# A change to a kernel

A Trainium2 kernel in Tile. Each change is traced through the code before it is run; then its result is given, and at the end why.

## The inputs

From the reference program:

~~~python
kernel_name = 'mk_adj_preln_d4_adj_256_d86bb6'
~~~

The reference program's inputs, by name, type and shape:

~~~text
x: float32 [128, 64, 256]
adj: float32 [64, 64]
L0_gnn_W1: float32 [512, 256]
L0_gnn_b1: float32 [512]
L0_gnn_g1: float32 [512]
L0_gnn_be1: float32 [512]
L0_gnn_W2: float32 [256, 512]
L0_gnn_b2: float32 [256]
L0_gnn_g2: float32 [256]
L0_gnn_be2: float32 [256]
L1_gnn_Wg0: float32 [256, 256]
L1_gnn_bg0: float32 [256]
L1_gnn_Wg1: float32 [256, 256]
L1_gnn_bg1: float32 [256]
L1_gnn_Wih: float32 [4, 1024, 256]
L1_gnn_Whh: float32 [4, 1024, 256]
L1_gnn_bih: float32 [4, 1024]
L1_gnn_bhh: float32 [4, 1024]
L2_gnn_Wqkv: float32 [256, 768]
L2_gnn_Wo: float32 [256, 256]
L3_gnn_W: float32 [256, 768]
~~~

## The kernel

This version passes the check below. Parts that the changes do not touch are left out, as marked.

~~~python
from contextlib import ExitStack
import concourse.bass as bass
import concourse.tile as tile
from concourse import mybir
from concourse.masks import make_identity
from concourse._compat import with_exitstack
F32 = mybir.dt.float32
AF = mybir.ActivationFunctionType
OP = mybir.AluOpType
AX = mybir.AxisListType
P = 128
EPS = 1e-5
# ... lines 13 to 36 left out
):
    nc = tc.nc
    B, T, D = x.shape
    H0 = w1t.shape[1]
    KD = D // P
# ... lines 42 to 44 left out
    SKIP = wih_t.shape[0]
    HEADS = 4
    HD = D // HEADS
    CH = 512
    NJ = CH // P
    NB = CH // T
    NCH = B * T // CH
    SUP = 2
    Q = P // 32
    assert 2 * T == P and D == 2 * P and HD * 2 == P and NCH % SUP == 0
# ... lines 55 to 57 left out
    res = ctx.enter_context(tc.tile_pool(name="res", bufs=1))
    small = ctx.enter_context(tc.tile_pool(name="small", bufs=4))
    def pool(name, bufs, side="left"):
        stack = ExitStack()
        return stack.enter_context(tc.tile_pool(name=name, bufs=bufs, side=side,
                                                reuse_waits="tile")), stack.close
    psum = []
    def banks_of(stage, **tags):
        if psum:
            psum.pop()[2]()
        stack = ExitStack()
        psum.append((stack.enter_context(tc.tile_pool(name=stage, bufs=1, space=bass.MemoryType.PSUM,
                                                      reuse_waits="tile")), tags, stack.close))
    def bank(name, tag="ps"):
        return psum[0][0].tile([P, CH], F32, tag=tag, name=name, bufs=psum[0][1][tag])
# ... lines 73 to 77 left out
    def rsqrt(dst, src, eps):
        nc.gpsimd.tensor_scalar(dst, src, eps, None, op0=OP.add)
        nc.gpsimd.tensor_tensor(dst, dst, mhalf[:, : dst.shape[1]], OP.pow)
# ... lines 81 to 89 left out
    def degrees(setup, others):
# ... lines 91 to 96 left out
        rsqrt(dinv, deg, 1.0)
        return dinv
    def normalized(setup, an, dinv):
        rows = setup.tile([P, P], F32, name="rows")
        nc.vector.tensor_scalar(rows, an, dinv, None, op0=OP.mult)
        pt = bank("pt_ahat")
        nc.tensor.transpose(pt[:, :P], rows, ident)
        return pt
    def masks(setup):
        causal = setup.tile([P, P], F32, name="causal")
        nc.gpsimd.affine_select(
            out=causal, in_=adj_bd, pattern=[[-1, P]], compare_op=OP.is_ge, fill=NEG, base=0,
            channel_multiplier=1,
        )
        for e in range(2):
            r = slice(e * T, (e + 1) * T)
            nc.vector.tensor_copy(mask2[r, :], causal[r, r])
            for i in range(2):
                nc.vector.tensor_scalar(mask3[r, i * T : (i + 1) * T], adj_bd[r, r], 0.0, NEG,
                                        op0=OP.is_equal, op1=OP.mult)
    def keep_busy(n, name):
        ps = bank(f"idle_{name}")
        for i in range(n):
            nc.tensor.transpose(ps[:, :P], ident, ident)
    def ln_stats(src, name, tiles=range(NJ)):
        n = len(tiles)
        st = small.tile([P, n, 6], F32, tag=f"ln_st{n}", name=f"st_{name}")
        mv = small.tile([P, n, 2], F32, tag=f"ln_mv{n}", name=f"mv_{name}")
        for i, j in enumerate(tiles):
            nc.vector.bn_stats(st[:, i, :], src[:, j, :])
            nc.vector.bn_aggr(mv[:, i, :], st[:, i, :])
        rstd = small.tile([P, n], F32, tag=f"ln_rstd{n}", name=f"rstd_{name}")
        rsqrt(rstd, mv[:, :, 1], EPS)
        return mv, rstd
    def ln_moments(src, name, tiles):
        n = len(tiles)
        st = small.tile([P, n, 6], F32, tag=f"ln_st{n}", name=f"st_{name}")
        mv = small.tile([P, n, 2], F32, tag=f"ln_mv{n}", name=f"mv_{name}")
        for i, j in enumerate(tiles):
            nc.vector.bn_stats(st[:, i, :], src[:, j, :])
            nc.vector.bn_aggr(mv[:, i, :], st[:, i, :])
            yield
        rstd = small.tile([P, n], F32, tag=f"ln_rstd{n}", name=f"rstd_{name}")
        rsqrt(rstd, mv[:, :, 1], EPS)
        yield mv, rstd
    def ln_apply(dst, src, mv, rstd, name, tiles=range(NJ), by_pool=False):
        n = len(tiles)
        nmr = small.tile([P, n], F32, tag=f"ln_nmr{n}", name=f"nmr_{name}")
        if by_pool:
            nc.gpsimd.tensor_tensor(nmr, mv[:, :, 0], rstd, OP.mult)
            nc.gpsimd.tensor_scalar(nmr, nmr, -1.0, None, op0=OP.mult)
        else:
            nc.vector.scalar_tensor_tensor(nmr, mv[:, :, 0], -1.0, rstd, op0=OP.mult, op1=OP.mult)
# ... lines 150 to 159 stand in the diff
            if j % 2:
                yield
    def half(r):
        return slice(r * T, (r + 1) * T)
    def aggregate(src, mat, name):
        banks = [bank(f"agg{e}_{name}").rearrange("p (k j t) -> p k j t", j=NJ, t=T) for e in range(2)]
        for j in range(NJ):
            for k in range(KD):
                for i in range(2):
                    for e in range(2):
                        f = slice(k * P + i * T, k * P + (i + 1) * T)
                        nc.tensor.matmul(banks[e][half(i), k, j, :], src[half(e), j, f],
                                         mat[half(e), half(e)], start=True, stop=True)
        return [ps.rearrange("p k j t -> p (k j) t") for ps in banks]
    def to_channels(dst, src, name):
        for k in range(KD):
            ps = bank(f"tc{k}_{name}")
            pv = ps.rearrange("p (a r h n) -> p h r a n", a=Q, r=2, h=2)
            for j in range(NJ):
                nc.tensor.transpose(pv[:, j // 2, j % 2], src[:, j, k * P : (k + 1) * P], ident)
            if k % 2 == 0:
                nc.vector.tensor_copy(dst[:, k, :], ps)
            else:
                nc.scalar.copy(dst[:, k, :], ps)
    def to_tokens(src, name):
        banks = [bank(f"at{h}_{name}") for h in range(NJ // 2)]
        for j in range(NJ):
            for k in range(KD):
                f = j % 2 * D + k * P
                nc.tensor.transpose(banks[j // 2][:, f : f + P], src(k, j), ident)
        return banks
    dram = ctx.enter_context(tc.tile_pool(name="dram", bufs=4, space=bass.MemoryType.DRAM))
    def put(mid, name, tag="far", bufs=12):
        far = dram.tile([P, Q, CH * KD // Q], F32, tag=tag, name=f"far_{name}", bufs=bufs)
        nc.sync.dma_start(far, mid)
        return far
    def get(dst, far):
        src = far.rearrange("(a t) b n -> b t a n", a=Q)
        for b in range(Q):
            nc.sync.dma_start(dst[b * 32 : (b + 1) * 32], src[b])
    def reorder(dst, far, pairs):
        for i in range(2):
            for e in range(2):
                q = 2 * i + e if pairs else 2 * e + i
                v = far.rearrange("(x y n) (z r) d -> x y n z (r d)", x=2, y=2, r=2)
                v = v.rearrange("e h n t d -> e t n h d") if pairs else v.rearrange(
# ... lines 206 to 214 left out
    def add_squares(dst, base, src):
        for h in range(2):
# ... lines 217 to 219 left out
            nc.vector.tensor_add(part(dst), part(base), src[:, q].rearrange("p q (n c) -> p q n c", c=32))
    def bn_steps(stats, bn, pool, name, biased):
        n = stats.shape[1]
        mv = pool.tile([P, n, 2], F32, name=f"mv_{name}")
        sc = pool.tile([P, n], F32, name=f"sc_{name}")
        sh = pool.tile([P, n], F32, name=f"sh_{name}")
        for m in range(n):
            one = slice(m, m + 1)
            nc.vector.bn_aggr(mv[:, m, :], stats[:, m, :, :].rearrange("p c s -> p (c s)"))
            rsqrt(sc[:, one], mv[:, m, 1:2], EPS)
            yield
            if not biased:
                nc.vector.tensor_add(mv[:, m, 0:1], mv[:, m, 0:1], bn[:, 0, one])
            nc.vector.tensor_mul(sc[:, one], sc[:, one], bn[:, 1, one])
            nc.vector.tensor_mul(sh[:, one], mv[:, m, 0:1], sc[:, one])
            nc.vector.tensor_sub(sh[:, one], bn[:, 2, one], sh[:, one])
            if not biased:
                nc.vector.scalar_tensor_tensor(sh[:, one], bn[:, 0, one], sc[:, one], sh[:, one],
                                               op0=OP.mult, op1=OP.add)
            yield sc, sh
# ... lines 240 to 257 left out
    z1, z1whole, h1, hs, aggs = {}, {}, {}, {}, {}
# ... lines 259 to 266 left out
    def shift0(c, late):
        for mv, rstd in late:
            nmr = small.tile([P, NJ], F32, tag=f"ln_nmr{NJ}", name=f"nmr_a{c}")
            nc.gpsimd.tensor_tensor(nmr, mv[:, :, 0], rstd, OP.mult)
            nc.gpsimd.tensor_scalar(nmr, nmr, -1.0, None, op0=OP.mult)
            shifts[c] = rstd, nmr
    def apply0(c, *tiles):
        if c >= NCH:
            return
        if c not in hs:
            hs[c] = l0.tile([P, NJ, D], F32, tag="h", name=f"h_{c}")
        rstd, nmr = shifts[c]
        for j in tiles:
            nc.scalar.activation(hs[c][:, j, :], xts[c][:, j, :], AF.Relu, bias=nmr[:, j : j + 1],
                                 scale=rstd[:, j : j + 1])
    def aggregate0(c, by_both=True):
        aggs[c] = l0.tile([P, KD, CH], F32, tag="agg", name=f"agg_{c}")
        dst = aggs[c].rearrange("p k (j e t) -> p e (k j) t", e=2, t=T)
        for e, ps in enumerate(aggregate(hs.pop(c), ahat_t, f"a{c}")):
# ... lines 286 to 294 left out
    def stats1(c, *ms):
        for m in ms:
            nc.vector.bn_stats(st1[:, m, c, :], z1[c][m])
# ... lines 298 to 349 left out
    def stats2(c, m):
        nc.vector.bn_stats(st2[:, m, c, :], z2[c][:, m, :])
    def new_h1(c):
        h1[c] = l0b.tile([P, KH, CH], F32, tag="h1", name=f"h1_{c}")
    class Seven2:
# ... lines 355 to 387 left out
        def stats(self, m):
            nc.vector.bn_stats(st2[:, m, self.c, :], z2[self.c][:, m, :])
    with tc.manual_schedule(engines={mybir.EngineType.PE, mybir.EngineType.DVE,
# ... lines 391 to 402 left out
        for c in range(2):
            hs[c] = l0.tile([P, NJ, D], F32, tag="h", name=f"h_{c}")
        nc.sync.dma_start(bn1_sb, bn1)
        others = setup.tile([P, P], F32, name="others")
        nc.vector.tensor_scalar(others, ident, -1.0, 1.0, op0=OP.mult, op1=OP.add)
# ... lines 408 to 410 left out
        stats = [ln_stats(xts[0], "a00", parts[0])]
# ... lines 412 to 418 left out
        stats.append(next(late))
        ln_apply(hs[0], xts[0], *stats[0], "a00", parts[0])
        nc.vector.tensor_scalar(ahat_t, pt[:, :P], dinv, None, op0=OP.mult)
        ln_apply(hs[0], xts[0], *stats[1], "a01", parts[1])
        stats = [ln_stats(xts[1], "a10", parts[0])]
        aggregate0(0)
        stats.append(ln_stats(xts[1], "a11", parts[1]))
        for i in range(2):
            ln_apply(hs[1], xts[1], *stats[i], f"a1{i}", parts[i])
        keep_busy(8, "c")
        load0(2)
        third = ln_stats(xts[2], "a2")
        agg = aggs.pop(0)
        new_z1(0)
        for m in range(KH):
            if 2 * m == KH:
                aggregate0(1)
                hs[2] = l0.tile([P, NJ, D], F32, tag="h", name="h_2")
                ln_apply(hs[2], xts[2], *third, "a2")
# ... lines 438 to 456 left out
    with tc.manual_schedule(engines={mybir.EngineType.PE, mybir.EngineType.DVE,
# ... lines 458 to 462 left out
        for _ in range(NJ):
# ... lines 464 to 483 left out
        more = sums_of(w2_sums, w2_sb.rearrange("p (i k) (m f) -> p i m k f", i=2, m=KD))
        for c in range(2, NCH - 1):
# ... lines 486 to 517 left out
            if c > 6 and more:
                more.pop(0)()
# ... lines 520 to 554 left out
    with tc.manual_schedule(engines={mybir.EngineType.PE}):
# ... lines 556 to 602 left out
        def weight_sums(p, q):
            w = stage.tile([P, 16, P], F32, tag="ws", name=f"ws_{p}_{q}", bufs=2)
            for i, src in enumerate((wih_t, whh_t)):
                nc.sync.dma_start(
                    w[:, 8 * i : 8 * i + 4, :].rearrange("p (k c) f -> p k (c f)", k=KD),
                    src[p - 1].rearrange("(k p) f -> p k f", p=P)[:, :, q * D : (q + 1) * D])
# ... lines 609 to 614 left out
            for at, n, src in ((0, 1, 0), (1, 7, 2), (8, 6, 10)):
                nc.sync.dma_start(far[:, at : at + n], w[:, src : src + n])
# ... lines 617 to 620 left out
    with tc.manual_schedule(engines={mybir.EngineType.PE, mybir.EngineType.DVE,
# ... lines 622 to 624 left out
        for c in range(2, NCH - 1):
# ... lines 626 to 645 left out
            if z:
                z.stats(0)
# ... lines 648 to 662 left out
            if z:
                z.stats(1)
# ... lines 665 to 684 left out
        a.stats(0)
# ... lines 686 to 688 left out
        a.stats(1)
    tc.no_sync_barrier()
    with tc.manual_schedule(engines={mybir.EngineType.PE}):
        c = NCH - 1
        banks = product2([c], False)
        for m in range(KD):
            nc.vector.bn_stats(st2[:, m, c, :], banks[c, m])
# ... lines 696 to 702 left out
    xs = {}
    w1, close_w1 = pool("w1", 1)
    l1, close_l1 = pool("l1", 2)
    l1r, close_l1r = pool("l1r", 2, "right")
# ... lines 707 to 715 left out
    def load_single():
        rest = l1.tile([P, KD, CH], F32, tag="cell", name="wih1_rest", bufs=1)[:, 0, : 3 * P]
# ... lines 718 to 729 left out
    coming = [(p, q) for _ in range(NCH // SUP) for p in range(2, SKIP + 1) for q in GATES]
    wsets = {}
    def load_sets(n):
        for _ in range(min(n, len(coming))):
# ... lines 734 to 737 left out
    def scaled(y, c, m):
# ... lines 739 to 742 left out
        else:
            nc.vector.tensor_scalar(y[:, m, :], z2[c][:, m, :], sc2[:, one], sh2[:, one],
                                    op0=OP.mult, op1=OP.add)
    def conv_tile(c):
        t = l1.tile([P, KD * CH], F32, tag="cv", name=f"cv_{c}", bufs=2)
# ... lines 748 to 772 left out
    def to_hT(c, e, ps):
        hT = hTs[c // SUP].rearrange("p k (t i j e) -> p i e k j t", i=SUP, j=NJ, e=2)[:, c % SUP]
        for k in range(KD):
            nc.scalar.activation(hT[:, e, k], ps.rearrange("p (k j) t -> p k j t", k=KD)[:, k], AF.Relu)
    def first_convolutions(c):
        xt = early[:, c].rearrange("p k n -> p (k n)").rearrange("p (j d) -> p j d", d=D)
        nc.sync.dma_start(xt, xr[c])
        y, h = conv_tile(c)
        for m in range(KD):
            scaled(y, c, m)
        banks = to_tokens(lambda k, j: y[:, k, j * P : (j + 1) * P], f"b{c}")
        yield
        xs[c] = res.tile([P, NJ, D], F32, tag=f"r{c}", name=f"xs_{c}")
        parts, stats = [range(2 * i, 2 * i + 2) for i in range(2)], []
        for i, ps in enumerate(banks):
            t = slice(2 * i, 2 * i + 2)
            nc.vector.tensor_add(xs[c][:, t, :], xt[:, t, :], ps.rearrange("p (j d) -> p j d", d=D))
            stats.append(ln_stats(xs[c], f"b{c}{i}", parts[i]))
            if not i:
                yield
        for i, part in enumerate(parts):
            ln_apply(h, xs[c], *stats[i], f"b{c}{i}", part)
            yield
        for e, ps in enumerate(aggregate(h, adjt_bd, f"b{c}")):
            if e:
                nc.scalar.copy(by_batch(y)[:, e], ps)
            else:
                nc.vector.tensor_copy(by_batch(y)[:, e], ps)
        yield
        v = early[:, SUP + c]
        bounded(v, product_v(c, y))
        yield
        biased(h, product_u(c, v))
        yield
        for e, ps in enumerate(aggregate(h, adjt_bd, f"c{c}")):
            to_hT(c, e, ps)
        yield
    def convolutions(c):
        y, h = conv_tile(c)
        for m in range(KD):
            scaled(y, c, m)
        yield
        mid = res.tile([P, Q, CH * KD // Q], F32, tag=f"r{c}", name=f"ym_{c}")
        for k in range(KD):
            nc.vector.transpose(
                mid.rearrange("p b (j k c) -> p k j b c", j=NJ, k=KD)[:, k],
                y[:, k, :].rearrange("p (j b t) -> p j b t", b=Q, t=32))
        far = put(mid, f"y{c}")
        dst = y.rearrange("p k (q n) -> p (k q) n", q=2)
        get(dst, far)
        xs[c] = res.tile([P, NJ, D], F32, tag=f"r{c}", name=f"xs_{c}")
        nc.sync.dma_start(xs[c], xr[c])
# ... lines 825 to 832 stand in the diff
        for e, ps in enumerate(banks):
            nc.vector.tensor_copy(by_batch(y)[:, e], ps)
        yield
        banks = product_v(c, y)
        yield
        bounded(y, banks)
        yield
        banks = product_u(c, y)
        yield
        biased(h, banks)
        yield
        banks = aggregate(h, adjt_bd, f"c{c}")
        yield
        for e, ps in enumerate(banks):
            to_hT(c, e, ps)
            yield
    BLOCKS = {1: (0, 7), 2: (1, 8), 3: (6, 13), 4: (2, 9), 5: (3, 10), 6: (4, 11), 7: (5, 12)}
    def columns_x(p, hv):
        nw, nb = hv.shape[2] // p, hv.shape[3]
        odd = nw % 2
        inner = nb // 2 if odd else nb
        def tokens(k, s, j):
            v = hv[:, k, s : s + (nw - 1) * p + 1 : p, :]
            if odd:
                return v[:, :, j * inner : (j + 1) * inner]
            return v[:, j * nw // 2 : (j + 1) * nw // 2, :]
        return nw, nb, inner, tokens
    def operands_x(p, hv, name, s):
        nw, nb, inner, tokens = columns_x(p, hv)
        m = nw * nb // 2
        t = l1.tile([P, 2 * CH], F32, tag="xd", name=f"xd_{name}_{s}", bufs=3)
        t = [t[:, i * m : (i + 1) * m].rearrange("p (a b) -> p a b", b=inner) for i in range(4)]
        b = {(k, j): tokens(k, s, j) for k in range(KD) for j in range(2)}
        for f in differences(nc.gpsimd, t, b[0, 0], b[0, 1], b[1, 0], b[1, 1]):
            f()
        return {5: t[0], 6: t[1], 7: t[2], 4: t[3], 1: b[0, 0], 2: b[1, 0], 3: b[1, 1]}
    def lstm(p, hv, name, follows, ox, ending):
        nw, nb, inner, tokens = columns_x(p, hv)
        n = nb * nw
        m = n // 2
        bs = bias[:, p - 1, :]
        odd = nw % 2
        def cols(s):
            return slice(s, s + (nw - 1) * p + 1, p)
        def folded(t):
            return t.rearrange("p (a b) -> p a b", b=inner)
        def columns_of(t):
            return t.rearrange("p (j a b) -> p j a b", j=2, b=inner)
        def natural(t):
# ... lines 882 to 891 stand in the diff
            nc.scalar.activation(gate(q, c, part), src, AF.Tanh if q == 2 else AF.Sigmoid,
                                 bias=bs[:, q * KD + c : q * KD + c + 1])
        halves = [slice(0, m), slice(m, n)]
        every = slice(0, n)
        def new_state(s, c, part, engine=nc.vector):
            if s < p - 1:
                nc.vector.tensor_mul(hn[:, c, part], gate(3, c, part), gate(2, c, part))
            elif part == every:
                nc.vector.tensor_mul(natural(hv[:, c, cols(s), :]), columns_of(gate(3, c)),
                                     columns_of(gate(2, c)))
            else:
                j = halves.index(part)
                engine.tensor_tensor(tokens(c, s, j), folded(gate(3, c, part)),
                                     folded(gate(2, c, part)), OP.mult)
        b = {(k, j): hn[:, k, halves[j]] for k in range(KD) for j in range(2)}
        dh = differences(nc.vector, [hd[:, i, :m] for i in range(4)], b[0, 0], b[0, 1], b[1, 0], b[1, 1])
        oh = {i: folded(a) for i, a in {1: b[0, 0], 2: b[1, 0], 3: b[1, 1], 4: hd[:, 3, :m],
                                        5: hd[:, 0, :m], 6: hd[:, 1, :m], 7: hd[:, 2, :m]}.items()}
        class First:
            def __init__(self, q, tags):
                self.q, self.ps = q, [bank(f"{t}{q}_{name}_{i}", t) for i, t in enumerate(tags)]
            def psum(self, kind):
                return self.ps[kind in (5, 3)][:, m:n] if kind in (2, 3) else self.ps[kind in (5, 3)][:, :m]
            def product(self, kind):
                nc.tensor.matmul(folded(self.psum(kind)), wsets[p, self.q][:, BLOCKS[kind][0], :], ox[0][kind],
                                 start=kind in (1, 5), stop=True, skip_group_check=True)
            def copy(self, c, j, kind):
                nc.scalar.copy(gate(self.q, c, halves[j]), self.psum(kind))
            def add(self, dst, a, kind):
                nc.vector.tensor_add(gate(self.q, dst[0], halves[dst[1]]),
                                     gate(self.q, a[0], halves[a[1]]), self.psum(kind))
        firsts = [First(q, tags) for q, tags in ((0, "yz"), (2, "yz"), (3, "xx"))]
        def all_first(*fs):
            for f in fs:
                for u in firsts:
                    f(u)
        def made(kind):
            return lambda u: u.product(kind)
        all_first(made(1), lambda u: u.copy(0, 0, 1), made(5), lambda u: u.copy(1, 1, 5))
        yield
        all_first(made(2), lambda u: u.add((0, 0), (0, 0), 2), made(3), made(6), lambda u: u.add((0, 1), (1, 1), 6),
                  made(7), lambda u: u.add((1, 1), (1, 1), 7), lambda u: u.add((0, 1), (0, 1), 3), made(4),
# ... lines 934 to 941 stand in the diff
        nc.vector.tensor_mul(cells[:, 1, :n], gate(0, 1), gate(2, 1))
        nc.scalar.activation(gate(2, 1), cells[:, 1, :n], AF.Tanh)
        new_state(0, 1, every)
        dh[1]()
        dh[2]()
        class Unit:
            def __init__(self, q, s):
                self.q, self.s = q, s
                self.banks, self.of = {}, {1: "x", 6: "x", 7: "x", 4: "x", 5: "y", 2: "z", 3: "z"}
            def psum(self, kind):
                return self.banks[self.of[kind]][:, m:n] if kind == 3 else self.banks[self.of[kind]][:, :m]
            def product(self, kind, parts="xh"):
                tag = self.of[kind]
                for part in parts:
                    first = tag not in self.banks
                    if first:
                        self.banks[tag] = bank(f"{tag}{self.q}_{name}_{self.s}", tag)
                    i = "xh".index(part)
                    nc.tensor.matmul(folded(self.psum(kind)), wsets[p, self.q][:, BLOCKS[kind][i], :],
                                     (ox[self.s] if part == "x" else oh)[kind], start=first,
                                     stop=(part == "h"), skip_group_check=True)
            def copy(self, kind):
                nc.scalar.copy(gate(self.q, kind // 5, halves[kind // 5]), self.psum(kind))
            def add(self, dst, a, kind):
                nc.vector.tensor_add(gate(self.q, *dst), gate(self.q, *a), self.psum(kind))
            def c11(self):
                self.add((0, halves[0]), (0, halves[0]), 2)
            def v5(self):
                self.add((0, halves[1]), (1, halves[1]), 3)
            def u4(self):
                self.add((0, halves[1]), (1, halves[1]), 6)
            def c12(self):
                self.add((0, halves[1]), (0, halves[1]), 3)
            def u5(self):
                self.add((0, halves[1]), (0, halves[1]), 6)
            def c22(self):
                self.add((1, halves[1]), (1, halves[1]), 7)
            def act(self, part):
                if part == 0:
                    act(self.q, 0, every, gate(self.q, 0))
                elif part == 1:
                    act(self.q, 1, halves[1], gate(self.q, 1, halves[1]))
                else:
                    act(self.q, 1, halves[0], self.psum(4))
        def each(us, *fs):
            for f in fs:
# ... lines 988 to 996 left out
        for s in range(1, p):
            last = s == p - 1
            B = [Unit(q, s) for q in (1, 3)]
            if not last:
# ... lines 1001 to 1009 left out
            if last:
                load_sets(2)
            nc.gpsimd.tensor_mul(gates[:, 0, :, :n], gates[:, 0, :, :n], gates[:, 2, :, :n])
            each(B, pe(1), do("copy", 1))
            each(B[:1], pe(2), do("v5"), do("c11"))
            if not last:
# ... lines 1016 to 1018 left out
            if last:
                each(B[1:], pe(3))
            A = [] if last else [Unit(q, s + 1) for q in (0, 2)]
            each(A, pe(5, "x"))
            def cell(c, part):
                nc.vector.tensor_mul(cells[:, c, part], cells[:, c, part], gate(1, c, part))
                nc.vector.tensor_add(cells[:, c, part], cells[:, c, part], gate(0, c, part))
                nc.scalar.activation(gate(2, c, part), cells[:, c, part], AF.Tanh)
            each(B[:1], do("u5"), do("act", 0))
            if last:
# ... lines 1029 to 1031 left out
                cell(0, every)
            else:
                each(B[1:], do("u5"), do("act", 0))
                each(B, pe(7))
                cell(0, every)
# ... lines 1037 to 1040 left out
            if not last:
# ... lines 1042 to 1045 left out
            cell(1, halves[1])
            B[1].act(2)
            cell(1, halves[0])
            new_state(s, 1, halves[1])
            if not last:
                dh[1]()
            new_state(s, 1, halves[0], nc.gpsimd if follows and last else nc.vector)
            if last:
                load_sets(2)
                ending()
            else:
                dh[2]()
            yield
    def residual(c, hT):
        i = c % SUP
        mid = l1r.tile([P, Q, CH * KD // Q], F32, tag="g", name=f"hm_{c}", bufs=3)
        for k in range(KD):
            for e in range(2):
                nc.vector.transpose(
                    mid.rearrange("p (e h) (j k c) -> p k e j h c", e=2, j=NJ, k=KD)[:, k, e],
                    hT[:, k, :].rearrange("p (h t i j e) -> p i e j h t", h=Q // 2, i=SUP, j=NJ,
                                          e=2)[:, i, e])
        far = put(mid, f"h{c}")
        yield
        dst = hT[:, i, :].rearrange("p (q n) -> p q n", q=Q)
        get(dst, far)
        yield
        add_squares(xs[c], xs[c], dst)
        yield
    KINDS1 = {1: 0, 2: 1, 4: 2, 5: 3, 6: 4, 7: 5, 3: 6}
    def blocks(sc, hv):
        def tokens(k, j):
            if sc:
                return hv[:, k, j * T // 2 : (j + 1) * T // 2, :].rearrange("p t b -> p (t b)")
            return hv[:, k, :, j * NB : (j + 1) * NB]
        return {(k, j): tokens(k, j) for k in range(KD) for j in range(2)}
    def block_sums(b, name):
        t = []
        for i in range(2):
            part = l1.tile([P, 2 * CH], F32, tag="xd", name=f"xd_{name}_{i}", bufs=3)
            for v in (part[:, :CH], part[:, CH:]):
                wide = b[0, 0].shape[1:]
                t.append(v.rearrange("p (a b) -> p a b", b=wide[1]) if len(wide) > 1 else v)
        a = b[0, 0], b[0, 1], b[1, 0], b[1, 1]
        for f in differences(nc.vector, t, *a)[:1] + differences(nc.gpsimd, t, *a)[1:]:
            f()
        return t
# ... lines 1093 to 1101 stand in the diff
        def at(g, c, j):
            return (more if j else cells)[:, c, :m] if g == 2 else gates[:, 2 * g + j, c, :m]
        right = {1: b[0, 0], 2: b[1, 0], 3: b[1, 1]}
        ys, xs_ = [[bank(f"{n}_{name}_{g}", tag) for g, tag in enumerate(tags)]
                   for n, tags in (("y1", "yyz"), ("x1", "zxx"))]
        def ps(g, kind):
            return (ys if kind in (2, 5, 3) else xs_)[g][:, :m]
        def product(kind):
            for g in range(3):
                nc.tensor.matmul(folded(ps(g, kind)), wih1[:, g, KINDS1[kind], :], right[kind],
                                 start=kind in (2, 5, 1), stop=True, skip_group_check=True)
        def act(g, c, j, src=None):
            q = GATES[g]
            nc.scalar.activation(at(g, c, j), at(g, c, j) if src is None else src,
                                 AF.Tanh if q == 2 else AF.Sigmoid,
                                 bias=bs[:, q * KD + c : q * KD + c + 1])
        def cell(engine, c, j):
            engine.tensor_tensor(at(0, c, j), at(0, c, j), at(1, c, j), OP.mult)
        def tanh(c, j):
            nc.scalar.activation(at(0, c, j), at(0, c, j), AF.Tanh)
        def state(c, j):
            nc.vector.tensor_mul(b[c, j], folded(at(2, c, j)), folded(at(0, c, j)))
        def copy(dst, kind):
            for g in range(3):
                nc.scalar.copy(at(g, *dst), ps(g, kind))
        def add(dst, kind):
            for g in range(3):
                nc.vector.tensor_add(at(g, *dst), at(g, *dst), ps(g, kind))
        product(2)
        copy((0, 0), 2)
        begun = bool(t)
        if not begun:
            yield
            t = block_sums(b, name)
        right.update(zip((5, 6, 7, 4), t))
        product(1)
        add((0, 0), 1)
        for g in range(3):
            act(g, 0, 0)
        cell(nc.gpsimd, 0, 0)
        if begun:
            yield
        product(5)
        copy((1, 1), 5)
        tanh(0, 0)
        product(6)
        copy((0, 1), 6)
        state(0, 0)
        yield
        product(3)
        add((0, 1), 3)
        for g in range(3):
            act(g, 0, 1)
        cell(nc.gpsimd, 0, 1)
        product(7)
        add((1, 1), 7)
        act(0, 1, 1)
        tanh(0, 1)
        act(1, 1, 1)
        act(2, 1, 1)
        state(0, 1)
        cell(nc.vector, 1, 1)
        yield
        product(4)
        act(0, 1, 0, ps(0, 4))
        tanh(1, 1)
        act(1, 1, 0, ps(1, 4))
        act(2, 1, 0, ps(2, 4))
        cell(nc.vector, 1, 0)
        tanh(1, 0)
        state(1, 1)
        state(1, 0)
# ... lines 1174 to 1179 stand in the diff
        def ending(p):
            if p < SKIP:
                operands[p + 1] = {s: operands_x(p + 1, hv, names[p + 1], s) for s in range(2)}
            elif sc < NCH // SUP - 1:
                nxt = hTs[sc + 1].rearrange("p k (t b) -> p k t b", t=T)
                operands[1] = block_sums(blocks(sc + 1, nxt), f"{sc + 1}_1")
        yield from single(blocks(sc, hv), names[1], operands.pop(1, None), lambda: ending(1))
        for p in range(2, SKIP + 1):
            yield from lstm(p, hv, names[p], p == SKIP and sc < NCH // SUP - 1, operands.pop(p),
                            lambda: ending(p))
    def new_hT(sc):
        hTs[sc] = l1r.tile([P, KD, SUP * CH], F32, tag="hT", name=f"hT_{sc}")
    st, steps = {}, {}
    def step(f):
        steps[f.__name__] = f
    def norm(c, l):
        st[c, "n" + l] = ln_stats(xs[c], f"n{l}_{c}")
    def apply(c, l, h):
        st[c, "h" + l] = h
        ln_apply(h, xs[c], *st.pop((c, "n" + l)), f"n{l}_{c}")
    def transposes(c, l, hT):
        st[c, "hT" + l] = hT.rearrange("p k (a n) -> p k a n", n=P)
        to_channels(hT, st[c, "h" + l], f"n{l}_{c}")
    far2 = {}
    def to_pairs(c):
        far = put(xs[c], f"n{c}")
        yield
        reorder(xs[c], far, True)
# ... lines 1208 to 1215 stand in the diff
        channel_squares(mid, h)
        far2[c] = put(mid, f"n2{c}", tag=f"n2{c}", bufs=1)
        yield
    def load2(c, hT):
# ... lines 1220 to 1232 stand in the diff
                                     mybir.EngineType.SP}):
        new_hT(0)
        early = l1.tile([P, 4, KD, CH], F32, tag="gates", name="early", bufs=1)
        convs = {c: (convolutions if c >= SUP else first_convolutions)(c) for c in range(NCH)}
        aheads = {c: ahead(c) for c in range(NCH - SUP)}
        for n, i in enumerate(START):
            if n == 5:
                nc.vector.tensor_add(c2, c2_ps[:, :D], bg1_sb)
                nc.vector.tensor_add(bias, bias, bias2)
            for at, fill, name in ((6, 16, "d"), (9, 6, "e"), (10, 6, "f")):
                if n == at:
                    keep_busy(fill, name)
            next(convs[i])
            if n == 1:
                singles = load_single()
                next(singles)
                load_sets(6)
            if n == 9:
                next(singles)
    banks_of("psum1", x=2, y=2, z=2, ps=2)
    tc.no_sync_barrier()
# ... lines 1254 to 1259 stand in the diff
                for n in places:
                    todo.setdefault(n, []).append(unit)
            if sc < last:
                for i in range(SUP):
                    units((CONV if sc else FIRST)[i], convs[(sc + 1) * SUP + i])
                new_hT(sc + 1)
            if sc:
                for i in range(SUP):
                    units(RESIDUAL[i], residual((sc - 1) * SUP + i, hTs[sc - 1]))
            else:
                units([0], convs[1])
            if sc > 1:
                for i in range(SUP):
                    units(LATE[i], aheads[(sc - 2) * SUP + i])
            if sc:
                for i in range(SUP):
                    units((FINAL if sc == last else AHEAD)[i], aheads[(sc - 1) * SUP + i])
            if sc + 1 < last:
                for i in range(SUP):
                    units(BEGUN[i], convs[(sc + 2) * SUP + i])
            n = -1
            for mark in lstms(sc, hTs[sc]):
                n = n + 0.5 if mark else int(n) + 1
                for u in todo.pop(n, ()):
                    next(u)
                if sc == last and n in IDLE:
                    keep_busy(IDLE[n], f"l{n}")
                if sc == last and n == 8:
                    new_hT(sc + 1)
                    for c in range(SUP):
                        load2(c, hTs[sc + 1][:, c, :].rearrange("p (q n) -> p q n", q=Q))
            assert not todo
    close_l1()
    close_w1()
    banks_of("psum2", ps=8)
    w2p, close_w2 = pool("w2", 1)
    l2, close_l2 = pool("l2", 2)
    wqv_sb = w2p.tile([P, KD, 2 * D], F32, name="wqv_sb")
    nc.sync.dma_start(wqv_sb, products_far)
    wqk_sb, wvo_sb = wqv_sb[:, :, :D], wqv_sb[:, :, D:]
    w3_sb = w2p.tile([P, KD, 3 * D], F32, name="w3_sb")
    nc.sync.dma_start(w3_sb, w3.rearrange("(k p) f -> p k f", p=P))
    def project_v(dst, hT, w, first, name, pairs=range(NJ // 2)):
        for t in pairs:
            ps = bank(f"v_{name}_{t}").rearrange("p (j d) -> p j d", d=D)
            for i in range(2):
                j = 2 * t + i
                for k in range(KD):
                    nc.tensor.matmul(ps[:, i, :], hT[:, k, j, :], w[:, k, first : first + D], start=(k == 0),
                                     stop=(k == KD - 1))
            nc.scalar.copy(dst[:, 2 * t : 2 * t + 2, :], ps)
    def project_t(m, hT, w, name):
        ps = bank(f"p{m}_{name}")
        for k in range(KD):
            nc.tensor.matmul(ps.rearrange("p (a n) -> p a n", n=P), w[:, k, m * P : (m + 1) * P],
                             hT[:, k], start=(k == 0), stop=(k == KD - 1))
        return ps
    def shifted(s, n, name):
        mx = small.tile([P, n], F32, tag=f"mx{n}", name=f"mx_{name}")
        nc.vector.tensor_reduce(mx, s, AX.X, OP.max)
        nc.gpsimd.tensor_tensor(s, s, mx[:, :, None].to_broadcast([P, n, T]), OP.subtract)
    def sums(s, n, name):
        sm = small.tile([P, n], F32, tag=f"sm{n}", name=f"sm_{name}")
        nc.vector.tensor_reduce(sm, s, AX.X, OP.add)
        return sm
    def divided(s, sm, n, name):
        rs = small.tile([P, n], F32, tag=f"rs{n}", name=f"rs_{name}")
        nc.vector.reciprocal(rs, sm)
        nc.vector.tensor_mul(s, s, rs[:, :, None].to_broadcast([P, n, T]))
    def transposed(dst, src, n, name):
        for b in range(0, n, NJ):
            w = min(n - b, NJ)
            ps = bank(f"tr_{name}_{b}")
            for i in range(w):
                nc.tensor.transpose(
                    ps[:, i * P : (i + 1) * P],
                    src[:, 2 * (b + i) : 2 * (b + i) + 2, :].rearrange("p r t -> p (r t)"), ident)
# ... lines 1337 to 1369 left out
    def score2(c):
# ... lines 1371 to 1378 left out
        nc.vector.scalar_tensor_tensor(s, ps, float(D) ** -0.5,
                                       mask2[:, None, :].to_broadcast([P, NJ, T]),
                                       op0=OP.mult, op1=OP.add)
# ... lines 1382 to 1394 left out
    def out2(c):
# ... lines 1396 to 1403 left out
        for r in range(2):
            nc.vector.tensor_add(pairs(xs[c], r), pairs(xs[c], r), ps[r])
    @step
    def keep(c):
        st[c, "far"] = put(xs[c], f"x{c}")
# ... lines 1409 to 1499 left out
    def norm3a(c):
        t = [small.tile([P, NJ, i], F32, tag=f"ln_{i}_4", name=f"st{i}_n3_{c}") for i in (6, 2)]
        st[c, "stats"] = t
        stats_of(c, range(2))
    def stats_of(c, tiles):
        stats, mv = st[c, "stats"]
        for j in tiles:
            nc.vector.bn_stats(stats[:, j, :], xs[c][:, j, :])
            nc.vector.bn_aggr(mv[:, j, :], stats[:, j, :])
    @step
    def norm3b(c):
        stats_of(c, range(2, NJ))
        mv = st.pop((c, "stats"))[1]
        rstd = small.tile([P, NJ], F32, tag="ln_rstd4", name=f"rstd_n3_{c}")
        rsqrt(rstd, mv[:, :, 1], EPS)
        st[c, "n3"] = mv, rstd
# ... lines 1516 to 1529 left out
    def masked(sv, ps):
        nc.vector.scalar_tensor_tensor(sv, ps, float(HD) ** -0.5,
                                       mask3[:, None, :].to_broadcast([P, ps.shape[1], 2 * T]),
                                       op0=OP.mult, op1=OP.add)
# ... lines 1534 to 1559 left out
    def products3(ps, att, v, t):
        for hd in range(HEADS):
            f = slice(hd * HD, (hd + 1) * HD)
            for e in range(2):
                for r in range(2):
                    nc.tensor.matmul(ps[r][half(e), f], att[half(r), t * HEADS + hd, half(e)],
# ... lines 1566 to 1580 left out
    def table(c):
        nc.scalar.activation(small.tile([P, 1], F32, tag="table", name="table"),
                             hTs[last][:, 0, :1], AF.Exp)
    ends = {NCH - SUP + i: residual(NCH - SUP + i, hTs[NCH // SUP - 1]) for i in range(SUP)}
# ... lines 1585 to 1587 left out
    def halves(f):
# ... lines 1589 to 1598 left out
    @halves
# ... lines 1600 to 1602 left out
    @halves
    def sum3(c, t):
        st[c, "sm3", t] = sums(st[c, "s3", t], N3, f"3{t}_{c}")
    @halves
    def divide3(c, t):
        divided(st[c, "s3", t], st[c, "sm3", t], N3, f"3{t}_{c}")
    @halves
# ... lines 1610 to 1622 left out
    @halves
# ... lines 1624 to 1627 left out
    @halves
# ... lines 1629 to 1644 left out
    FIRST = """table+0 load2+2 q2+0 copyq2+0 res1+14 res1+15 v2a+0 v2b+0 score2+0 res1+14 res1+15
# ... lines 1646 to 1650 left out
    LAST = """exp3-2 sum3-2 load3+0 divide3-2 qa-1 q5-1 c11-1 v3a-1 qb-1 c12-1 qc-1 turn3-2 qd-1 out3-2
# ... lines 1652 to 1654 left out
    assert (NCH, SUP) == (16, 2)
# ... lines 1656 to 1659 left out
    with tc.manual_schedule(engines={mybir.EngineType.PE, mybir.EngineType.DVE,
                                     mybir.EngineType.Activation, mybir.EngineType.Pool,
                                     mybir.EngineType.SP}):
        run(FIRST, 0)
# ... lines 1664 to 1667 left out
        run(THIRD, SUP + 1)
        run(ROUND.replace("exp3-3 q2+0 copyq2+0", "q2+0 copyq2+0 exp3-3"), SUP + 2)
        for c in range(SUP + 3, NCH - SUP - 1):
            run(ROUND, c)
        for c in range(NCH - SUP - 1, NCH - 1):
            run(NORM, c)
        run(ROUND.replace("load2+1", "").replace("qd-2", "qd-2 sums_h-1"), NCH - 1)
        run(LAST, NCH - 1)
# ... lines 1676 to 1678 left out
    psum.pop()[2]()
def kernel(**inputs):
# ... lines 1681 to 1708 left out
    for name, v in device.items():
        v = np.ascontiguousarray(v)
        arrays[f"in_{name}_dram"] = v
        args.append(nc.dram_tensor(f"in_{name}_dram", v.shape, mybir.dt.from_np(v.dtype),
                                   kind="ExternalInput").ap())
    args.append(nc.dram_tensor("out_dram", a["x"].shape, F32, kind="ExternalOutput").ap())
# ... lines 1715 to 1718 left out
~~~

## The check

Each version is built for the chip and then run in the instruction-level simulator with its race detector on. The run must end, and the outputs must be finite and agree with the reference within bounds. A version can fail by a data race, a semaphore race, a deadlock, NaN or inf, wrong values, a read of memory that it has not written, or a refusal by the build. The simulator fills memory that was never written with NaN and refuses most reads of bytes that still belong to an earlier tile. Tile gives a tile its slot at its first write; tiles of one tag take their slots in the order in which the code first writes them, while other ready work may be reordered; a deadlock over slots is found when the kernel is built.

## Change 1, to the kernel above

~~~diff
--- before.py
+++ after.py
@@ -150,10 +150,22 @@
         for i, j in enumerate(tiles):
             nc.scalar.activation(dst[:, j, :], src[:, j, :], AF.Relu, bias=nmr[:, i : i + 1],
                                  scale=rstd[:, i : i + 1])
+    def norm_halves(src, name):
+        st = small.tile([P, NJ, 6], F32, tag=f"ln_st{NJ}", name=f"st_{name}")
+        mv = small.tile([P, NJ, 2], F32, tag=f"ln_mv{NJ}", name=f"mv_{name}")
+        for j in range(NJ):
+            nc.vector.bn_stats(st[:, j, :], src[:, j, :])
+            nc.vector.bn_aggr(mv[:, j, :], st[:, j, :])
+            if j == NJ // 2 - 1:
+                yield
+        rstd = small.tile([P, NJ], F32, tag=f"ln_rstd{NJ}", name=f"rstd_{name}")
+        nmr = small.tile([P, NJ], F32, tag=f"ln_nmr{NJ}", name=f"nmr_{name}")
+        rsqrt(rstd, mv[:, :, 1], EPS)
+        nc.gpsimd.tensor_tensor(nmr, mv[:, :, 0], rstd, OP.mult)
+        nc.gpsimd.tensor_scalar(nmr, nmr, -1.0, None, op0=OP.mult)
+        yield rstd, nmr
     def apply_halves(dst, src, stats, name):
-        mv, rstd = stats
-        nmr = small.tile([P, NJ], F32, tag=f"ln_nmr{NJ}", name=f"nmr_{name}")
-        nc.vector.scalar_tensor_tensor(nmr, mv[:, :, 0], -1.0, rstd, op0=OP.mult, op1=OP.mult)
+        rstd, nmr = stats
         for j in range(NJ):
             nc.scalar.activation(dst[:, j, :], src[:, j, :], AF.Relu, bias=nmr[:, j : j + 1],
                                  scale=rstd[:, j : j + 1])
@@ -825,8 +837,8 @@
         yield
         add_squares(xs[c], xs[c], dst)
         yield
-        stats = ln_stats(xs[c], f"b{c}")
-        yield
+        for stats in norm_halves(xs[c], f"b{c}"):
+            yield
         yield from apply_halves(h, xs[c], stats, f"b{c}")
         banks = aggregate(h, adjt_bd, f"b{c}")
         yield
@@ -882,10 +894,7 @@
             if odd:
                 return t.rearrange("p a (j b) -> p j a b", j=2)
             return t.rearrange("p (j a) b -> p j a b", j=2)
-        gates = l1.tile([P, 4, KD, CH], F32, tag="gates", name=f"gates_{name}", bufs=1)
-        cells = l1.tile([P, KD, CH], F32, tag="cell", name=f"cell_{name}", bufs=1)
-        hn = l1.tile([P, KD, CH], F32, tag="hs", name=f"hs_{name}", bufs=1)
-        hd = l1.tile([P, 4, CH // 2], F32, tag="hd", name=f"hd_{name}", bufs=1)
+        gates, cells, hn, hd = lstm_tiles
         def gate(q, c, part=slice(0, n)):
             return gates[:, q, c, part]
         def act(q, c, part, src):
@@ -934,8 +943,8 @@
                   lambda u: act(u.q, 0, every, gate(u.q, 0)))
         nc.vector.tensor_mul(cells[:, 0, :n], gate(0, 0), gate(2, 0))
         nc.scalar.activation(gate(2, 0), cells[:, 0, :n], AF.Tanh)
-        all_first(lambda u: act(u.q, 1, halves[1], gate(u.q, 1, halves[1])),
-                  lambda u: act(u.q, 1, halves[0], u.psum(4)))
+        all_first(lambda u: act(u.q, 1, halves[0], u.psum(4)),
+                  lambda u: act(u.q, 1, halves[1], gate(u.q, 1, halves[1])))
         new_state(0, 0, every)
         dh[0]()
         yield "a"
@@ -1093,9 +1102,7 @@
     def single(b, name, t, ending):
         m = CH
         wide = b[0, 0].shape[1:]
-        gates = l1.tile([P, 4, KD, CH], F32, tag="gates", name=f"gates_{name}", bufs=1)
-        cells = l1.tile([P, KD, CH], F32, tag="cell", name=f"cell_{name}", bufs=1)
-        more = l1.tile([P, KD, CH], F32, tag="hs", name=f"hs_{name}", bufs=1)
+        gates, cells, more, _ = lstm_tiles
         bs = bias[:, 0, :]
         def folded(a):
             return a.rearrange("p (a b) -> p a b", b=wide[1]) if len(wide) > 1 else a
@@ -1174,6 +1181,7 @@
         ending()
         yield
     operands = {}
+    lstm_tiles = []
     def lstms(sc, hT):
         hv = hT.rearrange("p k (t b) -> p k t b", t=T)
         names = [f"{sc}_{p}" for p in range(SKIP + 1)]
@@ -1208,8 +1216,8 @@
         yield
     def ahead(c):
         yield from to_pairs(c)
-        stats = ln_stats(xs[c], f"n2_{c}")
-        yield
+        for stats in norm_halves(xs[c], f"n2_{c}"):
+            yield
         h = l1r.tile([P, NJ, D], F32, tag="g", name=f"h2_{c}", bufs=3)
         yield from apply_halves(h, xs[c], stats, f"n2_{c}")
         mid = l1r.tile([P, Q, CH * KD // Q], F32, tag="g", name=f"nm_{c}", bufs=3)
@@ -1220,13 +1228,13 @@
         get(hT, far2[c])
         st[c, "hT2"] = hT.rearrange("p a (k n) -> p k a n", k=KD)
     RESIDUAL = (0, 3, 5.5), (2, 5, 8.5)
-    CONV = (3, 4, 5, 5.5, 7, 8, 9, 10, 10), (5, 6, 9.5, 11, 11.5, 13, 14, 15, 15.5, 17, 18, 20)
-    BEGUN = (11, 11, 14.5, 17, 19, 21), (17.5, 19, 21)
-    FIRST = (1, 2, 3, 3, 4, 4, 5, 5.5, 7, 8, 9, 10, 10), (1, 2, 4.5, 5, 6, 9.5, 11, 11.5, 13, 14, 15, 15.5, 17, 18, 20)
+    CONV = (3, 4, 5, 5.5, 7, 8, 9, 10, 10), (5, 5, 6, 9.5, 11, 11.5, 13, 14, 15, 15.5, 17, 18, 20)
+    BEGUN = (11, 11, 14.5, 17, 17, 20, 21), (17.5, 19, 21)
+    FIRST = (1, 1, 1, 2, 3, 4, 4, 5, 5.5, 7, 8, 9, 10, 10), (1, 2, 4.5, 5, 5, 6, 9.5, 11, 11.5, 13, 14, 15, 15.5, 17, 18, 20)
     AHEAD = (6, 7), (9, 10)
-    LATE = (4.5, 5.5, 9, 9.5), (9, 11, 12, 19.5)
+    LATE = (4.5, 4.5, 5.5, 9, 21), (9, 9.5, 11, 12, 19.5)
     IDLE = {5: 4, 7: 18, 9: 10, 13: 14, 15: 8}
-    FINAL = (6, 7, 11, 12, 15, 15.5), (9, 10, 15, 16, 17, 17.5)
+    FINAL = (6, 7, 9, 9.5, 12, 15, 15.5), (9, 10, 11, 11.5, 16, 17, 17.5)
     START = (0, 1, 0, 0, 0, 1, 0, 1, 1, 0, 0, 1, 1, 0, 1, 2, 2)
     tc.no_sync_barrier()
     with tc.manual_schedule(engines={mybir.EngineType.PE, mybir.EngineType.DVE, mybir.EngineType.Pool,
@@ -1254,6 +1262,8 @@
     with tc.manual_schedule(engines={mybir.EngineType.PE, mybir.EngineType.DVE, mybir.EngineType.Pool,
                                      mybir.EngineType.Activation, mybir.EngineType.SP}):
         last = NCH // SUP - 1
+        lstm_tiles += [l1.tile(shape, F32, tag=tag, name=f"l_{tag}", bufs=1) for tag, shape in (
+            ("gates", [P, 4, KD, CH]), ("cell", [P, KD, CH]), ("hs", [P, KD, CH]), ("hd", [P, 4, CH // 2]))]
         for sc in range(last + 1):
             todo = {}
             def units(places, unit):
~~~

### Trace

1. Hunks in diff order.
   - `norm_halves` is new. It uses `small` tags `ln_st4`, `ln_mv4`, `ln_rstd4` and `ln_nmr4`, and it yields after j=1 and again at the end.
   - `apply_halves` now takes `(rstd, nmr)`.
   - `convolutions` uses `norm_halves`, which adds one yield.
   - `lstm` and `single` take shared tiles from `lstm_tiles` (l1 tags `gates`, `cell`, `hs`, `hd`).
   - Two `all_first` activations swap places.
   - `lstm_tiles = []` is added.
   - `ahead` uses `norm_halves`, one more yield. Its `h2_*` and `nm_*` tiles keep tag `g`, bufs=3.
   - The tables CONV, BEGUN, FIRST, LATE and FINAL change.
   - `lstm_tiles +=` allocates the four tiles once, before the loop over `sc`.

2. Operands of `norm_halves`. `st` is [P,4,6], `mv` [P,4,2], `rstd` and `nmr` [P,4], all SBUF. VectorE runs `bn_stats` and `bn_aggr`; GpSimd runs the power and two multiplies, all on SBUF. The value is still nmr = -(mean*rstd), and `tensor_scalar` has the same form as in `shift0`. All four columns of `mv` are written before `rsqrt(rstd, mv[:, :, 1], EPS)`. `for stats in norm_halves(...)` leaves `stats` at the last yielded pair; the first yield gives None, which is overwritten. No fault here.

3. Does each `convolutions` generator get exactly as many steps as it has yields? They come after `scaled`, after the `xs[c]` load, after `add_squares`, 2 from `norm_halves`, 2 from `apply_halves` (`if j % 2: yield`), then aggregate, copy, product_v, bounded, product_u, biased, aggregate, and two `to_hT`: 16.
   - Generator 2: two START entries plus 14 in `FIRST[0]` make 16.
   - Generator 3: `FIRST[1]` has 16.
   - Later even: BEGUN 7 + CONV 9 = 16. Later odd: 3 + 13 = 16.
   The counts agree.

4. `ahead` steps: #1 `put`; #2 `reorder`; #3 stats of j=0,1; #4 the rest with rstd and nmr; #5 allocate `h2_c` and apply j=0,1; #6 apply j=2,3; #7 `mid` (`nm_c`), `channel_squares(mid, h)`, `put`. That is 7. AHEAD 2 + LATE 5 = 7, and both FINAL rows have 7. The counts again agree, so no StopIteration arises. Counting alone does not settle where the steps land in time.

5. Shared LSTM tiles. `gates` has bufs=1, and `early` held that tag. `units([0], convs[1])` runs the eighth step of `first_convolutions(1)`, because START has seven 1s. The last printed use of `early` is `v = early[:, SUP + c]`, read by `product_u` in step seven, so `early` can be released before `l_gates` is first written. `wih1_rest` in tag `cell` belongs to `load_single`, whose two `next` calls precede the loop; its body is mostly left out. Reuse across phases becomes ordinary same-tile dependencies, which Tile tracks. Each phase's visible first accesses write: `copy((0, 0), 2)` in `single`, `u.copy(0, 0, 1)` in `lstm`.

6. Swapped activations. One writes `gate(q,1,halves[0])` from PSUM kind 4; the other reads and writes `gate(q,1,halves[1])` in place. The column ranges are disjoint, and the adds to half 1 come earlier in the list. This swap changes no value.

7. Tag `g` has three slots, used by `hm_*` (residual), `h2_*` and `nm_*`. How long does each live under the new tables? LATE[0] moved to `(4.5, 4.5, 5.5, 9, 21)`: #5 at 5.5 first writes `h2`, and #7, its last reader, falls at 21 instead of 9.5. LATE[1] has `h2` from 11 to 19.5.

8. A middle trip, sc=4 (AHEAD, not FINAL). `hm` tiles at 0 and 2 are drained by `far = put(mid, f"h{c}")`. `h2_4` is written at 5.5, `h2_5` at 11, `nm_5` at 19.5 takes the third slot. At 21 `nm_4` needs a slot while `h2_4` is live; `h2_5` was last read at 19.5 and frees. With slots taken from a free pool this fits; strict rotation would put `nm_4` on `h2_4`'s own slot. The middle trips do not need to be decided, given step 9.

9. The last trip, sc=7. `if sc > 1` schedules LATE for `aheads[10]` and `aheads[11]`; FINAL is chosen for `aheads[12]` and `aheads[13]`, with `(6, 7, 9, 9.5, 12, 15, 15.5)` for 12. By `n`:
   - 5.5: `h2_10` first written; last read at 21.
   - 11: `h2_11` first written; last read at 19.5.
   - 12: `h2_12` first written; last read by `channel_squares` at 15.5.
   - 15.5: `nm_12` first written, with `h2_12` as its source.
   At 15.5 three `h2` tiles are live and a fourth slot is needed.

10. Can anything release one in time? `h2_12` is an input to the very instructions that write `nm_12`. `h2_11` waits for its step at 19.5 and `h2_10` for its step at 21, both issued later in code order, and both running the same function `channel_squares`, hence the same engine or engines. The body of `channel_squares` is left out, but the loop sits in `manual_schedule` over PE, DVE, Pool, Activation and SP, so those later steps are not hoisted past the blocked one. The blocked write waits on releases queued behind itself: a cycle.

11. Check against the old tables, which must fit. Old `nm_10` came at 9.5, so `h2_10` was gone by 11. At old 15.5 the live set was `h2_11`, `h2_12`, `nm_12`: three. At old 17.5 it was `h2_11`, `h2_13`, `nm_13`: three, once `nm_12`'s put had drained. The old schedule fits exactly; the new one needs four.

12. Forecast. Operands, step counts and shared tiles hold on the printed lines. The certain fault is slot exhaustion of tag `g` at sc=7, n=15.5, under free-pool or rotating slots alike. Since Tile resolves slots when the kernel is built, it should appear there as a deadlock, ahead of any numeric result.

Verdict before the run: it deadlocks (chance of passing: 4 in 100).

### Result

The version deadlocked.

~~~text
DeadlockException: Deadlock detected!
Tile nm_12_13482 (needed by I-13483, InstStreamTranspose from kernel.py::224) is waiting for a slot of tag 'g' of pool 'l1r' (bufs=3); all of that tag's slots are held by h2_10_12817, h2_11_13182, h2_12_13273.
If the tiles on a line above must be live at the same time, raise bufs= for their tag or give some of them another tag.
  line 1725, in kernel: with tile.TileContext(nc) as tc:
~~~

## Trying a fix

Steps 9 and 10 found it: nm_12 lacks a slot of tag g (bufs=3) at 15.5, because h2_10, h2_11 and h2_12 hold all three. The 21 in `LATE[0]` set it off; the old 9.5 puts h2_10's last reader before 15.5, within the same buffers.

~~~diff
--- before.py
+++ after.py
@@ -1233,5 +1233,5 @@
     FIRST = (1, 1, 1, 2, 3, 4, 4, 5, 5.5, 7, 8, 9, 10, 10), (1, 2, 4.5, 5, 5, 6, 9.5, 11, 11.5, 13, 14, 15, 15.5, 17, 18, 20)
     AHEAD = (6, 7), (9, 10)
-    LATE = (4.5, 4.5, 5.5, 9, 21), (9, 9.5, 11, 12, 19.5)
+    LATE = (4.5, 4.5, 5.5, 9, 9.5), (9, 9.5, 11, 12, 19.5)
     IDLE = {5: 4, 7: 18, 9: 10, 13: 14, 15: 8}
     FINAL = (6, 7, 9, 9.5, 12, 15, 15.5), (9, 10, 11, 11.5, 16, 17, 17.5)
~~~

`LATE[0]` keeps five places, so step counts stay at seven. With 9.5, nm_10 is written and h2_10 released before 11; the first writes and last reads of tag g return to the places of the passing kernel, at most three live. The longer-lived `ln_rstd4` and `ln_nmr4` tiles overlap three at a time against four buffers. The remaining risk is a fault in the shared LSTM tiles that the build stop hid, which looks small. Chance of passing: 93 in 100.

The patched version passed the check.

The patched version passed the check and was not run on a chip. The run bears out the cause and shows no second fault behind it. The patch cures the fault for the check. It gives up one part of the change, the late place 21 for the seventh step of the even `ahead` generators, on every trip that uses `LATE`. The split statistics, shared tiles and swapped activations stay, though no run tested any of them alone.

## Why change 1 failed

The deciding rule is that a tile's first write needs a free slot among the tag's `bufs`, and a slot is freed only after the last use of its holder. `bufs=3` stands in the code of tag `g`. Before the change `LATE[0]` ended at 9.5, which put the last reader of each even `h2` tile in front of the odd one's first write at 11. On the last trip that left room for the `FINAL` tiles.

On a chip. The build stops while the instructions are being ordered, so no program exists and nothing reaches a chip.

The trace in hindsight. The forecast was right, and for the right cause. Steps 9 and 10 decided it: live ranges on the last trip, then no release ahead of the blocked write.

Recounted: 16 steps per `convolutions` generator, 7 per `ahead`, and for the old tables at 15.5 `h2_11`, `h2_12`, `nm_12`, which is three.

Step 10 rested on the left-out body of `channel_squares`; the message supplies the blocked instruction, a stream transpose. Step 8 left the middle trips open between a free pool and rotation. The message names only `nm_12`, so the middle trips likely fitted, which agrees with a free pool. The failing version has no numeric result, since its build stopped; the patched version keeps `norm_halves`, the shared tiles and the swapped activations, and its outputs agreed with the reference.

To carry over. When a schedule table moves the last reader of a tile later, list the live tiles of that tag at each first write, for every pairing of tables that some trip uses, the last trip's included, and compare the count with `bufs`.
